# A change to a kernel

A Trainium2 kernel in Tile for eight cores. Each change is traced through the code before it is run; then its result is given, and at the end why.

## The inputs

From the reference program:

~~~python
kernel_name = 'mk_adj_ffn_d1_adj_r2_54eb05'
~~~

The reference program's inputs, by name, type and shape, before any split over the cores:

~~~text
x: bfloat16 [1354, 256]
adj: bfloat16 [1354, 1354]
L0_gnn_Wq: bfloat16 [256, 2048]
L0_gnn_Wk: bfloat16 [256, 2048]
L0_gnn_Wv: bfloat16 [256, 2048]
L0_gnn_Wout: bfloat16 [2048, 256]
L0_ffn_Wg: bfloat16 [256, 8]
L0_ffn_bg: bfloat16 [8]
L0_ffn_W1: bfloat16 [8, 256, 1024]
L0_ffn_b1: bfloat16 [8, 1024]
L0_ffn_W2: bfloat16 [8, 1024, 256]
L0_ffn_b2: bfloat16 [8, 256]
~~~

## The kernel

This version passes the check below.

~~~python
import concourse.bass as bass
from concourse import mybir
BF = mybir.dt.bfloat16
F32 = mybir.dt.float32
ALU = mybir.AluOpType
ACTF = mybir.ActivationFunctionType
AX = mybir.AxisListType
ET = mybir.EngineType
N = 1354
D = 256
T = 170
MT = 11
NQ = 8 * T
KW = 1366
TS = (96, 74)
T0 = (0, 96)
EPS = 1e-5
def input_shard_spec():
    return {"L0_gnn_Wout": (("core_a", "core_b", "hbm"), None)}
def kernel(tc, ins, outs):
    nc = tc.nc
    groups = [list(range(8))]
    x, adj = ins["x"], ins["adj"]
    out = outs[0]
    pid = nc.partition_id()
    s0 = pid * 169 + pid // 4
    off = 6 - (pid % 4) * 2
    with (
        tc.sbuf_pool(name="const", bufs=1) as cst,
        tc.sbuf_pool(name="regA", bufs=1) as ra,
        tc.sbuf_pool(name="regB", bufs=1) as rb,
        tc.sbuf_pool(name="wff", bufs=1) as wf,
        tc.sbuf_pool(name="sm", bufs=1) as sm,
        tc.psum_pool(name="ps", bufs=1) as psp,
        tc.manual_schedule(engines={ET.PE, ET.Activation, ET.DVE, ET.SP, ET.Pool}),
    ):
        count = [0]
        def ptile(shape, dt, bank):
            count[0] += 1
            return psp.tile(shape, dt, name=f"ps{count[0]}", offset=2048 * bank)
        idb = cst.tile([128, 128], BF, name="idb")
        idf = cst.tile([128, 128], F32, name="idf")
        for t in (idb, idf):
            nc.gpsimd.memset(t[:], 0.0)
            nc.gpsimd.affine_select(out=t[:], in_=t[:], pattern=[[-1, 128]], compare_op=ALU.not_equal,
                                    fill=1.0, base=0, channel_multiplier=1)
        iot = cst.tile([128, 8], F32, name="iot")
        nc.gpsimd.iota(iot[:], pattern=[[1, 8]], base=0, channel_multiplier=0, allow_small_or_imprecise_dtypes=True)
        nhalf = cst.tile([128, 2], F32, name="nhalf")
        nc.vector.memset(nhalf[:], -0.5)
        onesf = cst.tile([1, 128], F32, name="onesf")
        nc.vector.memset(onesf[:], 1.0)
        scr = cst.tile([1, 8], F32, name="scr")
        nc.vector.memset(scr[:], 0.0)
        z16 = cst.tile([128, 176], BF, name="z16")
        nc.vector.memset(z16[:], 0.0)
        z10 = cst.tile([80, TS[1]], BF, name="z10")
        nc.vector.memset(z10[:], 0.0)
        wqkv = [ra.tile([128, 2, 2048], BF, name="w" + "qkv"[i], offset=8192 * i) for i in range(3)]
        nms = ["L0_gnn_Wq", "L0_gnn_Wk", "L0_gnn_Wv"]
        def load_w(eng, i, k):
            eng.dma_start(out=wqkv[i][:, k, :], in_=ins[nms[i]][128 * k : 128 * k + 128, :])
        wj = cst.tile([128, 512], BF, name="wj")
        nc.vector.memset(wj[:], 0.0)
        load_w(nc.scalar, 0, 0)
        nc.scalar.activation(out=scr[:, 0:1], in_=scr[:, 1:2], func=ACTF.Exp)
        xt = [sm.tile([TS[i], D], BF, name=f"x{i}") for i in range(2)]
        for i in range(2):
            nc.sync.dma_start(out=xt[i][:], in_=x[bass.ds(s0 + T0[i], TS[i]), :])
        adjS = rb.tile([86, 2, 1408], BF, name="adjS", offset=3 * 5504)
        AR = (86, 84)
        for h in range(2):
            nc.sync.dma_start(out=adjS[0 : AR[h], h, 0:N], in_=adj[bass.ds(s0 + 86 * h, AR[h]), :])
        load_w(nc.sync, 0, 1)
        for i in (1, 2):
            for k in range(2):
                load_w(nc.sync, i, k)
        wo = cst.tile([128, 2, D], BF, name="wo")
        nc.sync.dma_start(out=wo[:], in_=ins["L0_gnn_Wout"].rearrange("(k p) d -> p k d", p=128))
        wg = cst.tile([128, 2, 8], BF, name="wg")
        nc.sync.dma_start(out=wg[:], in_=ins["L0_ffn_Wg"].rearrange("(k p) e -> p k e", p=128))
        b1n = cst.tile([64, 128], BF, name="b1n")
        nc.sync.dma_start(out=b1n[:], in_=ins["L0_ffn_b1"].rearrange("e (f p) -> (e f) p", p=128))
        b2s = cst.tile([8, D], BF, name="b2s")
        nc.sync.dma_start(out=b2s[:], in_=ins["L0_ffn_b2"][:, :])
        bgs = cst.tile([1, 8], BF, name="bgs")
        nc.sync.dma_start(out=bgs[:], in_=ins["L0_ffn_bg"].rearrange("(o e) -> o e", o=1))
        qkv = [[rb.tile([128, KW], BF, name="qkv"[i] + f"T{dh}", offset=5504 * i + 2752 * dh) for dh in range(2)] for i in range(3)]
        qT, kT, vT = qkv
        vo = cst.tile([128, MT, D + 1], BF, name="vo")
        nc.gpsimd.memset(adjS[:, :, N:1408], 0.0)
        for dh in range(2):
            nc.gpsimd.memset(kT[dh][:, 1348:KW], 0.0)
        nc.gpsimd.memset(vo[:, :, D : D + 1], 1.0)
        nc.gpsimd.memset(vo[64:128, 10, 0:D], 0.0)
        ve1 = sm.tile([128, 2], F32, name="ve1")
        nc.vector.memset(ve1[:], 1.0)
        rs1 = sm.tile([128, 2], F32, name="rs1")
        mv1 = []
        for i, p in enumerate(TS):
            st = sm.tile([p, 6], F32, name=f"st{i}")
            nc.vector.bn_stats(out=st[:], in_=xt[i][:])
            mv = sm.tile([p, 2], F32, name=f"mv{i}")
            nc.vector.bn_aggr(out=mv[:], in_=st[:])
            nc.vector.tensor_scalar(out=ve1[:p, i : i + 1], in0=mv[:, 1:2], scalar1=EPS, scalar2=None, op0=ALU.add)
            mv1.append(mv)
        nc.gpsimd.tensor_tensor(out=rs1[:], in0=ve1[:], in1=nhalf[:], op=ALU.pow)
        with nc.allow_low_precision("0/1 selection"):
            nc.vector.tensor_reduce(out=z16[:, 80:96], in_=idb[:].rearrange("k (r a) -> k a r", a=16), axis=AX.X, op=ALU.add)
            nc.vector.tensor_reduce(out=z10[:, 64:74], in_=idb[0:80, 0:80].rearrange("k (r a) -> k a r", a=10), axis=AX.X, op=ALU.add)
        xn1 = []
        for i, p in enumerate(TS):
            xn = sm.tile([p, D], BF, name=f"xn{i}")
            nc.vector.tensor_scalar(out=xn[:], in0=xt[i][:], scalar1=mv1[i][:, 0:1], scalar2=rs1[:p, i : i + 1], op0=ALU.subtract, op1=ALU.mult)
            xn1.append(xn)
        amx = sm.tile([86, 2], F32, name="amx")
        junk = sm.tile([86, N], BF, name="junk")
        for h in range(2):
            nc.scalar.activation(out=junk[0 : AR[h], :], in_=adjS[0 : AR[h], h, 0:N], func=ACTF.Abs, accum_out=amx[0 : AR[h], h : h + 1])
        gown = sm.tile([128, MT, T], BF, name="gown")
        gall = sm.tile([128, 8, MT * T], BF, name="gall")
        xnT = cst.tile([128, 2, T], BF, name="xnT")
        def xn_transpose(i):
            p = TS[i]
            pt = ptile([128, 2, 96], BF, 6 + i)
            for k in range(2):
                nc.tensor.transpose(out=pt[:, k, :p], in_=xn1[i][:, 128 * k : 128 * k + 128], identity=idb[:p, :p])
            nc.vector.tensor_copy(xnT[:, :, T0[i] : T0[i] + p], pt[:, :, :p])
        def adj_transpose(lo, hi, bank):
            pt = ptile([128, 6, T], BF, bank)
            for m in range(lo, hi):
                for h in range(2):
                    nc.tensor.transpose(out=pt[:, m - lo, 86 * h : 86 * h + AR[h]], in_=adjS[0 : AR[h], h, 128 * m : 128 * m + 128],
                                        identity=idb[: AR[h], : AR[h]])
            ge = sm.tile([128, 6, T], BF, name=f"ge{lo}")
            nc.scalar.activation(out=ge[:, : hi - lo, :], in_=pt[:, : hi - lo, :], func=ACTF.Exp, scale=2.0)
            nc.vector.scalar_tensor_tensor(out=gown[:, lo:hi, :], in0=pt[:, : hi - lo, :], scalar=0.0, in1=ge[:, : hi - lo, :],
                                           op0=ALU.not_equal, op1=ALU.mult)
        wps = ptile([128, 512], F32, 5)
        for _ in range(9):
            nc.tensor.matmul(wps[:], lhsT=wj[:, 0:128], rhs=wj[:], start=True, stop=True)
        xn_transpose(0)
        xn_transpose(1)
        for h in range(2):
            nc.vector.tensor_scalar(out=adjS[0 : AR[h], h, N : N + 1], in0=amx[0 : AR[h], h : h + 1], scalar1=0.0, scalar2=None, op0=ALU.is_equal)
        adj_transpose(0, 6, 4)
        adj_transpose(6, 11, 3)
        osb = sm.tile([128, 10, D], BF, name="osb")
        osl = sm.tile([80, D], BF, name="osl")
        rcv = [sm.tile([128, 4, D], BF, name="rcv0"), sm.tile([128, 2, D], BF, name="rcv3"), sm.tile([128, 4, D], BF, name="rcv1"), sm.tile([80, D], BF, name="rcv2")]
        fin = [sm.tile([TS[i], D], BF, name=f"fin{i}") for i in range(2)]
        fall = [sm.tile([TS[i], 8, D], BF, name=f"fall{i}") for i in range(2)]
        with tc.collective(replica_groups=groups, shared_outs=[gall[:]] + [t[:] for t in rcv + fall], sems=7) as cc:
            inc = cc.remote_dma_broadcast_einops(gall[:], gown[:].rearrange("p m t -> p (m t)"), remote_sem=cc.sems[0], repeat="R p f -> S p R f")
            gtrig = cc.last_trigger
            cc.wait_inc(cc.sems[0], inc, acquire=[gall[:]])
            w1 = [wf.tile([128, 2, 1024], BF, name=f"w1_{e}") for e in range(8)]
            w2 = [wf.tile([128, 8, D], BF, name=f"w2_{e}") for e in range(8)]
            for e in range(8):
                ld = nc.sync.dma_start(out=w1[e][:], in_=ins["L0_ffn_W1"][e].rearrange("(k p) f -> p k f", p=128))
                if e == 0:
                    tc.add_manual_dep(ld.ins, gtrig.ins.name, mybir.DependencyInfo(mybir.DependencyClass.Sync, mybir.DependencyReason.DATA), reason="after the broadcast")
                nc.sync.dma_start(out=w2[e][:], in_=ins["L0_ffn_W2"][e].rearrange("(f p) d -> p f d", p=128))
            def project(ps, i, dh, c0, c1):
                for c in range(c0, c1):
                    for k in range(2):
                        o = 512 * (c // 3 - c0 // 3) + (c % 3) * T
                        nc.tensor.matmul(ps[:, o : o + T], lhsT=wqkv[i][:, k, 256 * c + 128 * dh : 256 * c + 128 * dh + 128],
                                         rhs=xnT[:, k, :], start=(k == 0), stop=(k == 1))
            def shifted(i, dh):
                return qkv[i][dh][:, bass.ds(off, 1360)].rearrange("p (n c) -> p c n", c=8)
            for i in range(2):
                for dh in range(2):
                    ps = ptile([128, 1536], F32, 3 * dh)
                    project(ps, i, dh, 0, 8)
                    cp = nc.vector.tensor_copy if dh else nc.scalar.copy
                    dst = shifted(i, dh)
                    cp(dst[:, 0:6, :].rearrange("p (b c) n -> p b c n", b=2),
                       ps[:, 0:1024].rearrange("p (b x) -> p b x", b=2)[:, :, 0:510].rearrange("p b (c n) -> p b c n", c=3))
                    cp(dst[:, 6:8, :], ps[:, 1024:1364].rearrange("p (c n) -> p c n", c=2))
            def v_unit(u):
                dh, b = u // 3, u % 3
                c0, c1 = 3 * b, min(3 * b + 3, 8)
                ps = ptile([128, 512], F32, 6 + u % 2)
                project(ps, 2, dh, c0, c1)
                nc.vector.tensor_copy(shifted(2, dh)[:, c0:c1, :], ps[:, 0 : (c1 - c0) * T].rearrange("p (c n) -> p c n", n=T))
            def vo_unit(u):
                ps = ptile([128, 2, D], F32, 6 + u % 2)
                ms = [m for m in (2 * u, 2 * u + 1) if m < MT]
                for i, m in enumerate(ms):
                    p = 128 if m < 10 else 74
                    for dh in range(2):
                        nc.tensor.matmul(ps[:p, i, :], lhsT=vT[dh][:, 6 + 128 * m : 6 + 128 * m + p], rhs=wo[:, dh, :],
                                         start=(dh == 0), stop=(dh == 1))
                p = 128 if u < 5 else 74
                nc.vector.tensor_copy(vo[:p, ms[0] : ms[-1] + 1, 0:D], ps[:p, 0 : len(ms), :])
            g4 = gall[:].rearrange("p r (m t) -> p r m t", t=T)
            PT = []
            def scores(m):
                p = 128 if m < 10 else 75
                ps = ptile([128, 1536], F32, 3 * (m % 2))
                for dh in range(2):
                    for n0 in (0, 512, 1024):
                        n1 = min(n0 + 512, N)
                        nc.tensor.matmul(ps[:p, n0:n1], lhsT=kT[dh][:, 6 + 128 * m : 6 + 128 * m + p], rhs=qT[dh][:, 6 + n0 : 6 + n1],
                                         start=(dh == 0), stop=(dh == 1))
                pt = ra.tile([128, NQ], BF, name=f"P{m}", offset=2752 * m)
                main = pt[:p, 0:1280].rearrange("p (j h r a) -> p h r j a", j=10, h=2, r=4)
                last = pt[:p, 1280:NQ].rearrange("p (h r a) -> p h r a", h=2, r=4)
                src = ps[:p, 0:N].rearrange("p (h x) -> p h x", h=2)[:, :, 0:676].rearrange("p h (r t) -> p h r t", t=169)
                srl = ps[:p, 160 : 160 + N].rearrange("p (h x) -> p h x", h=2)[:, :, 0:676].rearrange("p h (r t) -> p h r t", t=169)
                nc.scalar.activation(out=main, in_=src[:, :, :, 0:160].rearrange("p h r (j a) -> p h r j a", a=16), func=ACTF.Exp, scale=1.0 / 16)
                nc.scalar.activation(out=last, in_=srl[:, :, :, 0:10], func=ACTF.Exp, scale=1.0 / 16)
                PT.append(pt)
            def times_adj(m):
                p = 128 if m < 10 else 75
                pt = PT[m]
                mj = pt[:p, 0:1280].rearrange("p (j r a) -> p j r a", j=10, r=8)
                nc.vector.tensor_tensor(out=mj, in0=mj, in1=g4[:p, :, m, 0:160].rearrange("p r (j a) -> p j r a", a=16), op=ALU.mult)
                lj = pt[:p, 1280:NQ].rearrange("p (r a) -> p r a", r=8)
                nc.vector.tensor_tensor(out=lj, in0=lj, in1=g4[:p, :, m, 160:170], op=ALU.mult)
            v_unit(0)
            v_unit(1)
            for m in range(4):
                scores(m)
                v_unit(2 + m)
            scores(4)
            vo_unit(0)
            scores(5)
            vo_unit(1)
            scores(6)
            vo_unit(2)
            scores(7)
            vo_unit(3)
            times_adj(0)
            times_adj(1)
            scores(8)
            vo_unit(4)
            times_adj(2)
            times_adj(3)
            scores(9)
            vo_unit(5)
            times_adj(4)
            times_adj(5)
            scores(10)
            for m in range(6, MT):
                times_adj(m)
            wgf = cst.tile([128, 2, 8], F32, name="wgf")
            nc.vector.tensor_copy(wgf[:], wg[:])
            bgf = cst.tile([1, 8], F32, name="bgf")
            nc.vector.tensor_copy(bgf[:], bgs[:])
            b1T = cst.tile([128, 64], F32, name="b1T")
            b1p = ptile([128, 64], BF, 7)
            nc.tensor.transpose(out=b1p[:], in_=b1n[:], identity=idb[:64, :64])
            nc.vector.tensor_copy(b1T[:], b1p[:])
            nc.scalar.activation(out=scr[:, 2:3], in_=scr[:, 1:2], func=ACTF.Gelu)
            rc = cst.tile([128, MT], F32, name="rc")
            def attend(j):
                a = 16 if j < 10 else 10
                ps = ptile([128, D + 1], F32, j % 4)
                for m in range(MT):
                    p = 128 if m < 10 else 75
                    nc.tensor.matmul(ps[: 8 * a, :], lhsT=PT[m][:p, 128 * j : 128 * j + 8 * a], rhs=vo[:p, m, :],
                                     start=(m == 0), stop=(m == MT - 1))
                nc.vector.reciprocal(rc[: 8 * a, j : j + 1], ps[: 8 * a, D : D + 1])
                dst = osb[:, j, :] if j < 10 else osl[:]
                nc.scalar.mul(dst, ps[: 8 * a, 0:D], rc[: 8 * a, j : j + 1])
            def send(i, dst, src):
                inc = cc.remote_dma_broadcast_einops(dst, src, remote_sem=cc.sems[i], rearrange="R (S a) f -> S (R a) f")
                cc.wait_inc(cc.sems[i], inc, acquire=[dst])
            x2T = [cst.tile([128, 2, TS[i]], BF, name=f"x2T{i}") for i in range(2)]
            x2Tf = [cst.tile([128, 2, TS[i]], F32, name=f"x2Tf{i}") for i in range(2)]
            wbc = [cst.tile([128, 8, TS[i]], BF, name=f"wbc{i}") for i in range(2)]
            wT = [cst.tile([8, TS[i]], BF, name=f"wT{i}") for i in range(2)]
            base, xn2 = [None, None], [None, None]
            x1s, mvs, rss = [None, None], [None, None], [None, None]
            def head_sum(i):
                p = TS[i]
                ps = ptile([128, D], F32, 4)
                tiles = [(rcv[0], 4), (rcv[1], 2)] if i == 0 else [(rcv[2], 4)]
                j = 0
                for rt, nj in tiles:
                    for jj in range(nj):
                        nc.tensor.matmul(ps[:p, :], lhsT=z16[:, 80 - 16 * j : 80 - 16 * j + p], rhs=rt[:, jj, :], start=(j == 0), stop=(i == 0 and j == 5))
                        j += 1
                if i == 1:
                    nc.tensor.matmul(ps[:p, :], lhsT=z10[:, :], rhs=rcv[3][:], start=False, stop=True)
                x1 = sm.tile([p, D], F32, name=f"x1{i}")
                nc.vector.tensor_tensor(out=x1[:], in0=ps[:p, :], in1=xt[i][:], op=ALU.add)
                st = sm.tile([p, 6], F32, name=f"st2{i}")
                nc.vector.bn_stats(out=st[:], in_=x1[:])
                mv = sm.tile([p, 2], F32, name=f"mv2{i}")
                nc.vector.bn_aggr(out=mv[:], in_=st[:])
                ve = sm.tile([p, 1], F32, name=f"ve2{i}")
                nc.vector.tensor_scalar(out=ve[:], in0=mv[:, 1:2], scalar1=EPS, scalar2=None, op0=ALU.add)
                rs = sm.tile([p, 1], F32, name=f"rs2{i}")
                nc.gpsimd.tensor_tensor(out=rs[:], in0=ve[:], in1=nhalf[:p, 0:1], op=ALU.pow)
                x1s[i], mvs[i], rss[i] = x1, mv, rs
            def normalise(i):
                p = TS[i]
                xn = sm.tile([p, D], F32, name=f"xm{i}")
                nc.vector.tensor_scalar(out=xn[:], in0=x1s[i][:], scalar1=mvs[i][:, 0:1], scalar2=rss[i][:], op0=ALU.subtract, op1=ALU.mult)
                b = sm.tile([p, D], F32, name=f"base{i}")
                nc.gpsimd.tensor_tensor(out=b[:], in0=x1s[i][:], in1=xn[:], op=ALU.add)
                base[i], xn2[i] = b, xn
            def tok_transpose(i):
                p = TS[i]
                pt = ptile([128, 2, 96], F32, 5)
                for k in range(2):
                    nc.tensor.transpose(out=pt[:, k, :p], in_=xn2[i][:, 128 * k : 128 * k + 128], identity=idf[:p, :p])
                nc.scalar.copy(x2T[i][:], pt[:, :, :p])
                nc.vector.tensor_copy(x2Tf[i][:], pt[:, :, :p])
            gw = [None, None]
            tops = [None, None]
            def gate(i):
                p = TS[i]
                lg = ptile([128, 8], F32, 6)
                for k in range(2):
                    nc.tensor.matmul(lg[:p, :], lhsT=x2Tf[i][:, k, :], rhs=wgf[:, k, :], start=(k == 0), stop=False)
                nc.tensor.matmul(lg[:p, :], lhsT=onesf[:, :p], rhs=bgf[:], start=False, stop=True)
                l = sm.tile([p, 8], F32, name=f"l{i}")
                nc.vector.tensor_copy(l[:], lg[:p, :])
                m8 = sm.tile([p, 8], F32, name=f"m8{i}")
                nc.vector.max(out=m8[:], in_=l[:])
                df = sm.tile([p, 1], F32, name=f"df{i}")
                nc.vector.tensor_tensor(out=df[:], in0=m8[:, 0:1], in1=m8[:, 1:2], op=ALU.subtract)
                th = sm.tile([p, 1], F32, name=f"th{i}")
                nc.scalar.activation(out=th[:], in_=df[:], func=ACTF.Tanh, scale=0.5)
                ix = sm.tile([p, 8], mybir.dt.uint32, name=f"ix{i}")
                nc.vector.max_index(out=ix[:], in_max=m8[:], in_values=l[:])
                ixf = sm.tile([p, 2], F32, name=f"ixf{i}")
                nc.vector.tensor_copy(ixf[:], ix[:, 0:2])
                tops[i] = (th, ixf)
            def gate_weights(i):
                p = TS[i]
                th, ixf = tops[i]
                w12 = sm.tile([p, 2], F32, name=f"w12{i}")
                nc.vector.tensor_scalar(out=w12[:, 0:1], in0=th[:], scalar1=0.5, scalar2=0.5, op0=ALU.mult, op1=ALU.add)
                nc.vector.tensor_scalar(out=w12[:, 1:2], in0=th[:], scalar1=-0.5, scalar2=0.5, op0=ALU.mult, op1=ALU.add)
                wa = sm.tile([p, 8], F32, name=f"wa{i}")
                nc.vector.tensor_scalar(out=wa[:], in0=iot[:p, :], scalar1=ixf[:, 0:1], scalar2=w12[:, 0:1], op0=ALU.is_equal, op1=ALU.mult)
                wb = sm.tile([p, 8], F32, name=f"wb{i}")
                nc.vector.tensor_scalar(out=wb[:], in0=iot[:p, :], scalar1=ixf[:, 1:2], scalar2=w12[:, 1:2], op0=ALU.is_equal, op1=ALU.mult)
                w = sm.tile([p, 8], BF, name=f"gw{i}")
                nc.vector.tensor_tensor(out=w[:], in0=wa[:], in1=wb[:], op=ALU.add)
                gw[i] = w
            def gate_bcast(i):
                p = TS[i]
                for q in range(2):
                    pw = ptile([128, 4, 96], F32, 4 + q)
                    for e in range(4):
                        nc.tensor.matmul(pw[:, e, :p], lhsT=gw[i][:, 4 * q + e : 4 * q + e + 1].broadcast_to([p, 128]), rhs=idb[:p, :p], start=True, stop=True)
                    nc.scalar.copy(wbc[i][:, 4 * q : 4 * q + 4, :], pw[:, :, :p])
                pw = ptile([8, 96], BF, 6)
                nc.tensor.transpose(out=pw[:, :p], in_=gw[i][:], identity=idb[:p, :p])
                nc.scalar.copy(wT[i][:], pw[:, :p])
            acc = [None, None]
            hs, hws = {}, {}
            units = [(i, e) for i in range(2) for e in range(8)]
            both = ptile([128, 512], F32, 7)
            def up(u):
                i, e = units[u]
                p = TS[i]
                ps = ptile([128, 2, 512], F32, 2 * (u % 2))
                for f in range(8):
                    for k in range(2):
                        nc.tensor.matmul(ps[:, f // 4, (f % 4) * p : (f % 4) * p + p], lhsT=w1[e][:, k, 128 * f : 128 * f + 128],
                                         rhs=x2T[i][:, k, :], start=(k == 0), stop=(k == 1))
                h = rb.tile([128, 8, 96], BF, name=f"h{u % 2}", offset=1536 * (u % 2), tag=f"h{u % 2}")
                nc.vector.tensor_tensor(out=h[:, :, :p].rearrange("p (b f) t -> p b f t", b=2),
                                        in0=ps[:, :, 0 : 4 * p].rearrange("p b (f t) -> p b f t", f=4),
                                        in1=b1T[:, 8 * e : 8 * e + 8].rearrange("p (b f) -> p b f", b=2).unsqueeze(3).broadcast_to([128, 2, 4, p]), op=ALU.add)
                g = rb.tile([128, 8, 96], BF, name=f"g{u % 2}", offset=1536 * (2 + u % 2), tag=f"g{u % 2}")
                nc.scalar.activation(out=g[:, :, :p], in_=h[:, :, :p], func=ACTF.Gelu)
                hs[u] = g
            def weigh(u):
                i, e = units[u]
                p = TS[i]
                hw = rb.tile([128, 8, 96], BF, name=f"hw{u % 3}", offset=1536 * (4 + u % 3), tag=f"hw{u % 3}")
                nc.vector.tensor_tensor(out=hw[:, :, :p], in0=hs[u][:, :, :p], in1=wbc[i][:, e, :].unsqueeze(1).broadcast_to([128, 8, p]), op=ALU.mult)
                hws[u] = hw
            def down(u):
                i, e = units[u]
                p = TS[i]
                if e == 0:
                    acc[i] = both[:, 192 * i : 192 * i + 192].rearrange("p (k t) -> p k t", k=2)
                for f in range(8):
                    for dh in range(2):
                        nc.tensor.matmul(acc[i][:, dh, :p], lhsT=w2[e][:, f, 128 * dh : 128 * dh + 128], rhs=hws[u][:, f, :p],
                                         start=(e == 0 and f == 0 and dh == 0), stop=(e == 7 and f == 7), skip_group_check=True)
                if e == 0:
                    for dh in range(2):
                        nc.tensor.matmul(acc[i][:, dh, :p], lhsT=b2s[:, 128 * dh : 128 * dh + 128], rhs=wT[i][:], start=False, stop=False, skip_group_check=True)
            def finish(i):
                p = TS[i]
                mo = sm.tile([128, 2, 96], BF, name=f"mo{i}")
                nc.scalar.copy(mo[:, :, :p], acc[i][:, :, :p])
                pt = ptile([96, 2, 128], BF, 6)
                for k in range(2):
                    nc.tensor.transpose(out=pt[:p, k, :], in_=mo[:, k, :p], identity=idb[:, :])
                nc.vector.tensor_tensor(out=fin[i][:], in0=pt[:p].rearrange("p k d -> p (k d)"), in1=base[i][:], op=ALU.add)
                inc = cc.remote_dma_broadcast_einops(fall[i][:].rearrange("p r d -> p r d"), fin[i][:], remote_sem=cc.sems[4 + i], repeat="R p f -> S p R f")
                cc.wait_inc(cc.sems[4 + i], inc, acquire=[fall[i][:]])
                ov = out.rearrange("(h x) d -> h x d", h=2)
                rows = ov[:, 0:676, :].rearrange("h (r t) d -> t h r d", t=169)
                if i == 0:
                    for hf in range(2):
                        nc.sync.dma_start(out=rows[0:p, hf], in_=fall[i][:, 4 * hf : 4 * hf + 4, :])
                else:
                    nc.sync.dma_start(out=rows[96:169, 0], in_=fall[i][0:73, 0:4, :])
                    nc.scalar.dma_start(out=rows[96:169, 1], in_=fall[i][0:73, 4:8, :])
                    nc.sync.dma_start(out=ov[0, 676:677, :], in_=fall[i][73:74, 3, :])
                    nc.scalar.dma_start(out=ov[1, 676:677, :], in_=fall[i][73:74, 7, :])
            def flat(ap):
                return ap.rearrange("p j d -> p (j d)")
            for j in range(4):
                attend(j)
            send(1, flat(rcv[0][:]), flat(osb[:, 0:4, :]))
            attend(4)
            attend(5)
            send(6, flat(rcv[1][:]), flat(osb[:, 4:6, :]))
            attend(6)
            attend(7)
            head_sum(0)
            attend(8)
            normalise(0)
            attend(9)
            send(2, flat(rcv[2][:]), flat(osb[:, 6:10, :]))
            tok_transpose(0)
            attend(10)
            send(3, rcv[3][:], osl[:])
            gate(0)
            up(0)
            gate_weights(0)
            up(1)
            gate_bcast(0)
            up(2)
            weigh(0)
            weigh(1)
            for u in range(3, 18):
                down(u - 3)
                if u < 16:
                    up(u)
                if u < 17:
                    weigh(u - 1)
                if u == 3:
                    head_sum(1)
                if u == 4:
                    normalise(1)
                if u == 5:
                    tok_transpose(1)
                if u == 6:
                    gate(1)
                if u == 7:
                    gate_weights(1)
                if u == 8:
                    gate_bcast(1)
                if u == 11:
                    finish(0)
            down(15)
            finish(1)
~~~

## The check

Each version is built for the chip and then run in the instruction-level simulator with its race detector on. The run must end, and the outputs must be finite and agree with the reference within bounds. A version can fail by a data race, a semaphore race, a deadlock, NaN or inf, wrong values, a read of memory that it has not written, or a refusal by the build. The simulator fills memory that was never written with NaN and refuses most reads of bytes that still belong to an earlier tile. Tile gives a tile its slot at its first write; tiles of one tag take their slots in the order in which the code first writes them, while other ready work may be reordered; a deadlock over slots is found when the kernel is built.

## Change 1, to the kernel above

~~~diff
--- before.py
+++ after.py
@@ -114,9 +114,10 @@
             nc.vector.tensor_scalar(out=xn[:], in0=xt[i][:], scalar1=mv1[i][:, 0:1], scalar2=rs1[:p, i : i + 1], op0=ALU.subtract, op1=ALU.mult)
             xn1.append(xn)
         amx = sm.tile([86, 2], F32, name="amx")
+        nc.vector.memset(amx[:], 0.0)
         junk = sm.tile([86, N], BF, name="junk")
         for h in range(2):
-            nc.scalar.activation(out=junk[0 : AR[h], :], in_=adjS[0 : AR[h], h, 0:N], func=ACTF.Abs, accum_out=amx[0 : AR[h], h : h + 1])
+            nc.scalar.activation(out=junk[0 : AR[h], :], in_=adjS[0 : AR[h], h, 0:N], func=ACTF.Square, scale=1e17, accum_out=amx[0 : AR[h], h : h + 1])
         gown = sm.tile([128, MT, T], BF, name="gown")
         gall = sm.tile([128, 8, MT * T], BF, name="gall")
         xnT = cst.tile([128, 2, T], BF, name="xnT")
@@ -148,9 +149,10 @@
         osb = sm.tile([128, 10, D], BF, name="osb")
         osl = sm.tile([80, D], BF, name="osl")
         rcv = [sm.tile([128, 4, D], BF, name="rcv0"), sm.tile([128, 2, D], BF, name="rcv3"), sm.tile([128, 4, D], BF, name="rcv1"), sm.tile([80, D], BF, name="rcv2")]
-        fin = [sm.tile([TS[i], D], BF, name=f"fin{i}") for i in range(2)]
-        fall = [sm.tile([TS[i], 8, D], BF, name=f"fall{i}") for i in range(2)]
+        fin = [sm.tile([TS[i], D + 2], BF, name=f"fin{i}") for i in range(2)]
+        fall = [sm.tile([TS[i], 8, D + 2], BF, name=f"fall{i}") for i in range(2)]
         with tc.collective(replica_groups=groups, shared_outs=[gall[:]] + [t[:] for t in rcv + fall], sems=7) as cc:
+            ring = [cc]
             inc = cc.remote_dma_broadcast_einops(gall[:], gown[:].rearrange("p m t -> p (m t)"), remote_sem=cc.sems[0], repeat="R p f -> S p R f")
             gtrig = cc.last_trigger
             cc.wait_inc(cc.sems[0], inc, acquire=[gall[:]])
@@ -169,15 +171,17 @@
                                          rhs=xnT[:, k, :], start=(k == 0), stop=(k == 1))
             def shifted(i, dh):
                 return qkv[i][dh][:, bass.ds(off, 1360)].rearrange("p (n c) -> p c n", c=8)
+            def project_copy(i, dh):
+                ps = ptile([128, 1536], F32, 3 * dh)
+                project(ps, i, dh, 0, 8)
+                cp = nc.vector.tensor_copy if dh else nc.scalar.copy
+                dst = shifted(i, dh)
+                cp(dst[:, 0:6, :].rearrange("p (b c) n -> p b c n", b=2),
+                   ps[:, 0:1024].rearrange("p (b x) -> p b x", b=2)[:, :, 0:510].rearrange("p b (c n) -> p b c n", c=3))
+                cp(dst[:, 6:8, :], ps[:, 1024:1364].rearrange("p (c n) -> p c n", c=2))
             for i in range(2):
                 for dh in range(2):
-                    ps = ptile([128, 1536], F32, 3 * dh)
-                    project(ps, i, dh, 0, 8)
-                    cp = nc.vector.tensor_copy if dh else nc.scalar.copy
-                    dst = shifted(i, dh)
-                    cp(dst[:, 0:6, :].rearrange("p (b c) n -> p b c n", b=2),
-                       ps[:, 0:1024].rearrange("p (b x) -> p b x", b=2)[:, :, 0:510].rearrange("p b (c n) -> p b c n", c=3))
-                    cp(dst[:, 6:8, :], ps[:, 1024:1364].rearrange("p (c n) -> p c n", c=2))
+                    project_copy(i, dh)
             def v_unit(u):
                 dh, b = u // 3, u % 3
                 c0, c1 = 3 * b, min(3 * b + 3, 8)
@@ -255,6 +259,7 @@
             nc.vector.tensor_copy(b1T[:], b1p[:])
             nc.scalar.activation(out=scr[:, 2:3], in_=scr[:, 1:2], func=ACTF.Gelu)
             rc = cst.tile([128, MT], F32, name="rc")
+            nc.vector.memset(rc[:], 1.0)
             def attend(j):
                 a = 16 if j < 10 else 10
                 ps = ptile([128, D + 1], F32, j % 4)
@@ -265,9 +270,50 @@
                 nc.vector.reciprocal(rc[: 8 * a, j : j + 1], ps[: 8 * a, D : D + 1])
                 dst = osb[:, j, :] if j < 10 else osl[:]
                 nc.scalar.mul(dst, ps[: 8 * a, 0:D], rc[: 8 * a, j : j + 1])
+            def attend_max(j, qp):
+                a = 16 if j < 10 else 10
+                w = 8 * a
+                arow = ra.tile([128, 1408], BF, name="arow", offset=5504, tag="arow")
+                nc.gpsimd.memset(arow[:, N:1408], 0.0)
+                for r in range(8):
+                    nc.sync.dma_start(out=arow[a * r : a * r + a, 0:N], in_=adj[169 * r + r // 4 + 16 * j : 169 * r + r // 4 + 16 * j + a, :])
+                ps = ptile([128, 1536], F32, 0)
+                for dh in range(2):
+                    for n0 in (0, 512, 1024):
+                        n1 = min(n0 + 512, N)
+                        nc.tensor.matmul(ps[:w, n0:n1], lhsT=qp[dh][:, 128 * j : 128 * j + w], rhs=qkv[1][dh][:, 6 + n0 : 6 + n1],
+                                         start=(dh == 0), stop=(dh == 1))
+                s = ra.tile([128, N], F32, name="s", offset=8448, tag="s")
+                nc.scalar.mul(s[:w], ps[:w, 0:N], 1.0 / 16)
+                nc.vector.scalar_tensor_tensor(out=s[:w], in0=arow[:w, 0:N], scalar=2.0, in1=s[:w], op0=ALU.mult, op1=ALU.add)
+                nc.vector.scalar_tensor_tensor(out=s[:w], in0=arow[:w, 0:N], scalar=0.0, in1=s[:w], op0=ALU.not_equal, op1=ALU.mult)
+                mk = ra.tile([128, N], F32, name="mk", offset=13952, tag="mk")
+                nc.vector.tensor_scalar(out=mk[:w], in0=arow[:w, 0:N], scalar1=0.0, scalar2=-1e6, op0=ALU.is_equal, op1=ALU.mult)
+                nc.vector.tensor_tensor(out=s[:w], in0=s[:w], in1=mk[:w], op=ALU.add)
+                st = sm.tile([128, 4], F32, name="smst", tag="smst")
+                nc.vector.tensor_reduce(out=st[:w, 0:1], in_=s[:w], axis=AX.X, op=ALU.max)
+                nc.vector.tensor_scalar(out=st[:w, 1:2], in0=st[:w, 0:1], scalar1=-1.0, scalar2=None, op0=ALU.mult)
+                nc.scalar.activation(out=s[:w], in_=s[:w], func=ACTF.Exp, bias=st[:w, 1:2], accum_out=st[:w, 2:3])
+                nc.vector.reciprocal(st[:w, 3:4], st[:w, 2:3])
+                pb = ra.tile([128, 1408], BF, name="pb", offset=19456, tag="pb")
+                nc.gpsimd.memset(pb[:, N:1408], 0.0)
+                nc.vector.scalar_tensor_tensor(out=pb[:w, 0:N], in0=arow[:w, 0:N], scalar=0.0, in1=s[:w], op0=ALU.not_equal, op1=ALU.mult)
+                pT = ra.tile([128, MT, 128], BF, name="pT", offset=22400, tag="pT")
+                for b in range(2):
+                    ms = range(8) if b == 0 else range(8, MT)
+                    pp = ptile([128, 8, 128], BF, 4 + b)
+                    for m in ms:
+                        nc.tensor.transpose(out=pp[:, m % 8, :w], in_=pb[:w, 128 * m : 128 * m + 128], identity=idb[:w, :w])
+                    nc.vector.tensor_copy(pT[:, 8 * b : 8 * b + len(ms), :w], pp[:, 0 : len(ms), :w])
+                po = ptile([128, D], F32, 6)
+                for m in range(MT):
+                    p = 128 if m < 10 else 74
+                    nc.tensor.matmul(po[:w, :], lhsT=pT[:p, m, :w], rhs=vo[:p, m, 0:D], start=(m == 0), stop=(m == MT - 1))
+                dst = osb[:, j, :] if j < 10 else osl[:]
+                nc.scalar.mul(dst, po[:w, :], st[:w, 3:4])
             def send(i, dst, src):
-                inc = cc.remote_dma_broadcast_einops(dst, src, remote_sem=cc.sems[i], rearrange="R (S a) f -> S (R a) f")
-                cc.wait_inc(cc.sems[i], inc, acquire=[dst])
+                inc = ring[0].remote_dma_broadcast_einops(dst, src, remote_sem=ring[0].sems[i], rearrange="R (S a) f -> S (R a) f")
+                ring[0].wait_inc(ring[0].sems[i], inc, acquire=[dst])
             x2T = [cst.tile([128, 2, TS[i]], BF, name=f"x2T{i}") for i in range(2)]
             x2Tf = [cst.tile([128, 2, TS[i]], F32, name=f"x2Tf{i}") for i in range(2)]
             wbc = [cst.tile([128, 8, TS[i]], BF, name=f"wbc{i}") for i in range(2)]
@@ -391,6 +437,23 @@
                 if e == 0:
                     for dh in range(2):
                         nc.tensor.matmul(acc[i][:, dh, :p], lhsT=b2s[:, 128 * dh : 128 * dh + 128], rhs=wT[i][:], start=False, stop=False, skip_group_check=True)
+            def range_check():
+                bad = sm.tile([128, 2], F32, name="bad")
+                nc.vector.memset(bad[:], 0.0)
+                lim = sm.tile([128, MT], F32, name="lim")
+                nc.vector.tensor_scalar(out=lim[:], in0=rc[:], scalar1=1e-30, scalar2=1e10, op0=ALU.max, op1=ALU.min)
+                nc.vector.tensor_tensor(out=lim[:], in0=lim[:], in1=rc[:], op=ALU.not_equal)
+                nc.vector.tensor_reduce(out=bad[:, 0:1], in_=lim[:], axis=AX.X, op=ALU.max)
+                lia = sm.tile([86, 2], F32, name="lia")
+                nc.vector.tensor_scalar(out=lia[:], in0=amx[:], scalar1=576e34, scalar2=None, op0=ALU.is_gt)
+                nc.vector.tensor_reduce(out=bad[:86, 1:2], in_=lia[:], axis=AX.X, op=ALU.max)
+                return bad
+            def range_flag(bad):
+                ones = sm.tile([128, 96], F32, name="ones")
+                nc.gpsimd.memset(ones[:], 1.0)
+                ps = ptile([96, 2], F32, 6)
+                nc.tensor.matmul(ps[:], lhsT=ones[:], rhs=bad[:], start=True, stop=True)
+                nc.vector.tensor_copy(fin[0][:, D : D + 2], ps[:])
             def finish(i):
                 p = TS[i]
                 mo = sm.tile([128, 2, 96], BF, name=f"mo{i}")
@@ -398,19 +461,19 @@
                 pt = ptile([96, 2, 128], BF, 6)
                 for k in range(2):
                     nc.tensor.transpose(out=pt[:p, k, :], in_=mo[:, k, :p], identity=idb[:, :])
-                nc.vector.tensor_tensor(out=fin[i][:], in0=pt[:p].rearrange("p k d -> p (k d)"), in1=base[i][:], op=ALU.add)
-                inc = cc.remote_dma_broadcast_einops(fall[i][:].rearrange("p r d -> p r d"), fin[i][:], remote_sem=cc.sems[4 + i], repeat="R p f -> S p R f")
-                cc.wait_inc(cc.sems[4 + i], inc, acquire=[fall[i][:]])
+                nc.vector.tensor_tensor(out=fin[i][:, 0:D], in0=pt[:p].rearrange("p k d -> p (k d)"), in1=base[i][:], op=ALU.add)
+                inc = ring[0].remote_dma_broadcast_einops(fall[i][:], fin[i][:], remote_sem=ring[0].sems[4 + i], repeat="R p f -> S p R f")
+                ring[0].wait_inc(ring[0].sems[4 + i], inc, acquire=[fall[i][:]])
                 ov = out.rearrange("(h x) d -> h x d", h=2)
                 rows = ov[:, 0:676, :].rearrange("h (r t) d -> t h r d", t=169)
                 if i == 0:
                     for hf in range(2):
-                        nc.sync.dma_start(out=rows[0:p, hf], in_=fall[i][:, 4 * hf : 4 * hf + 4, :])
+                        nc.sync.dma_start(out=rows[0:p, hf], in_=fall[i][:, 4 * hf : 4 * hf + 4, 0:D])
                 else:
-                    nc.sync.dma_start(out=rows[96:169, 0], in_=fall[i][0:73, 0:4, :])
-                    nc.scalar.dma_start(out=rows[96:169, 1], in_=fall[i][0:73, 4:8, :])
-                    nc.sync.dma_start(out=ov[0, 676:677, :], in_=fall[i][73:74, 3, :])
-                    nc.scalar.dma_start(out=ov[1, 676:677, :], in_=fall[i][73:74, 7, :])
+                    nc.sync.dma_start(out=rows[96:169, 0], in_=fall[i][0:73, 0:4, 0:D])
+                    nc.scalar.dma_start(out=rows[96:169, 1], in_=fall[i][0:73, 4:8, 0:D])
+                    nc.sync.dma_start(out=ov[0, 676:677, :], in_=fall[i][73:74, 3, 0:D])
+                    nc.scalar.dma_start(out=ov[1, 676:677, :], in_=fall[i][73:74, 7, 0:D])
             def flat(ap):
                 return ap.rearrange("p j d -> p (j d)")
             for j in range(4):
@@ -455,7 +518,53 @@
                     gate_weights(1)
                 if u == 8:
                     gate_bcast(1)
+                    bad = range_check()
+                if u == 9:
+                    range_flag(bad)
                 if u == 11:
                     finish(0)
             down(15)
             finish(1)
+            flag = sm.tile([1, 1], mybir.dt.int32, name="flag")
+            nc.vector.tensor_reduce(out=flag[:], in_=fall[0][0:1, :, D : D + 2], axis=AX.XY, op=ALU.max)
+            unsafe = nc.values_load(flag[:], min_val=0, max_val=256)
+        with tc.If(unsafe > 0):
+            with tc.collective(replica_groups=groups, shared_outs=[t[:] for t in rcv + fall], sems=7) as cc:
+                ring[0] = cc
+                for i in range(2):
+                    wqkv[i] = ra.tile([128, 2, 2048], BF, name="r" + "qk"[i], offset=8192 * i)
+                    for k in range(2):
+                        load_w(nc.sync, i, k)
+                    for dh in range(2):
+                        qkv[i][dh] = rb.tile([128, KW], BF, name="qk"[i] + f"R{dh}", offset=5504 * i + 2752 * dh)
+                        nc.gpsimd.memset(qkv[i][dh][:], 0.0)
+                    for dh in range(2):
+                        project_copy(i, dh)
+                qp = [ra.tile([128, NQ], BF, name=f"qp{dh}", offset=2752 * dh) for dh in range(2)]
+                for dh in range(2):
+                    for h in range(2):
+                        for r in range(4):
+                            o = 6 + 677 * h + 169 * r
+                            nc.vector.tensor_copy(qp[dh][:, 0:1280].rearrange("p (j h r a) -> p h r j a", j=10, h=2, r=4)[:, h, r],
+                                                  qkv[0][dh][:, o : o + 160].rearrange("p (j a) -> p j a", a=16))
+                            nc.vector.tensor_copy(qp[dh][:, 1280 + 10 * (4 * h + r) : 1290 + 10 * (4 * h + r)], qkv[0][dh][:, o + 160 : o + 170])
+                for j in range(MT):
+                    attend_max(j, qp)
+                send(1, flat(rcv[0][:]), flat(osb[:, 0:4, :]))
+                send(6, flat(rcv[1][:]), flat(osb[:, 4:6, :]))
+                send(2, flat(rcv[2][:]), flat(osb[:, 6:10, :]))
+                send(3, rcv[3][:], osl[:])
+                for i in range(2):
+                    head_sum(i)
+                    normalise(i)
+                    tok_transpose(i)
+                    gate(i)
+                    gate_weights(i)
+                    gate_bcast(i)
+                for u in range(16):
+                    up(u)
+                    weigh(u)
+                    down(u)
+                nc.vector.memset(fin[0][:, D : D + 2], 0.0)
+                for i in range(2):
+                    finish(i)
~~~

### Trace

1. The diff, in order.
 - `amx` gets a memset. The adjacency reduction becomes `ACTF.Square` with `scale=1e17`.
 - `fin[i]` and `fall[i]` grow from D = 256 to D + 2 = 258 columns. `ring = [cc]` holds the collective.
 - The q/k projection body moves into `project_copy(i, dh)`. PSUM banks are still 0-2 and 3-5.
 - `rc` gets a memset to 1.0.
 - `attend_max(j, qp)` is new: `ra` tiles at offsets 5504, 8448, 13952, 19456 and 22400, tile `smst`, and PSUM banks 0-2, 4, 5 and 6.
 - `send` and `finish` go through `ring[0]`. `range_check` and `range_flag` are new (tiles `bad`, `lim`, `lia`, `ones`; bank 6).
 - `finish` writes `fin[i][:, 0:D]`, broadcasts `fin[i][:]`, and stores `0:D` to `out`.
 - `range_check` is called at u == 8 and `range_flag` at u == 9.
 - After `finish(1)`, `flag` is reduced and loaded. `tc.If(unsafe > 0)` holds a second collective and a recomputation from the q/k projection on.

2. `amx`. Is every byte that `range_check` reads written? `lia` reads `amx[:]`, 86 x 2. The activations write 86 rows of column 0 and 84 rows of column 1. Rows 84 and 85 of column 1 come from `nc.vector.memset(amx[:], 0.0)`, traced before the activations. The Square of 1e17*x is 1e34*x². For |x| = 1 a row of 1354 ones sums to 1.35e37, below the fp32 maximum, and bf16 `junk` has fp32's exponent range. The later test `is_equal` 0.0 on `amx` still finds empty rows, since any ordinary nonzero entry gives a positive sum. The memset line closes the read.

3. `rc`. `attend(10)` writes only 80 rows of column 10, while `lim` reads all 128 rows and 11 columns. `nc.vector.memset(rc[:], 1.0)` fills rows 80-127, and 1.0 lies inside the limits. All eleven reciprocals are traced before u == 8. Closed.

4. `project_copy`. The moved body has the same banks, the same `shifted(i, dh)` and the same copy engines. The loop calls it for (0,0), (0,1), (1,0), (1,1), as before. `qkv` and `wqkv` are looked up at call time, so later reassignment does not touch the first pass. No change there.

5. `range_check` and `range_flag`. `bad` is zeroed over [128, 2], then column 0 is written over 128 rows and column 1 over 86. The fp32 matmul has `lhsT` [128, 96] and `rhs` [128, 2], giving PSUM [96, 2] in bank 6. `gate_bcast(1)` used bank 6 at u = 8 and `finish(0)` uses it at u = 11, so u = 9 falls between them and tile dependencies serialise the bank. `ones` is filled by `nc.gpsimd.memset`, an SBUF target, which is legal. The VectorE copy out of PSUM writes `fin[0][:, D : D + 2]`, 96 rows in SBUF. Values are integers up to 128, exact in bf16. Order against `finish(0)` is u = 9 before u = 11.

6. Who writes each column of `fin` before the broadcast reads it? For i = 0, `fin[0][:, 0:D]` comes from the `tensor_tensor` in `finish(0)`, and columns 256-257 come from `range_flag`. The read of 96 x 258 is covered.
 For i = 1, `fin[1]` is [74, 258] bf16. `finish(1)` writes `fin[i][:, 0:D]`, columns 0-255. Then it issues `remote_dma_broadcast_einops(fall[i][:], fin[i][:], ...)`, which reads 74 x 258.
 Columns 256-257 need a writer. Besides that broadcast, every line naming `fin`: the tile line (no fill), `range_flag` with index 0, `finish` with `0:D`, and `nc.vector.memset(fin[0][:, D : D + 2], 0.0)`, index 0 again and inside the If. None writes `fin[1][:, 256:258]`. The 4 bytes per partition on 74 partitions are unwritten on all eight cores.

7. Does anything spare those bytes? Before the change the tile was 256 wide and fully written, so the broadcast read only written data. Now the source is `fin[i][:]` for both i. `sm` has bufs=1 and `fin1` has its own name, so no earlier tile's data lies there, and the simulator holds NaN in those bytes. The copies of `fall[1]` to `out` use `0:D`, so the NaN never reaches `out`, and `flag` reads only `fall[0]`. The outputs would be finite. The check nevertheless counts a read of unwritten memory as a failure, and this DMA is such a read, unconditional and outside the If.

8. `flag`. `fall[0][0:1, :, D : D + 2]` is [1, 8, 2] and is reduced over both free axes by max into int32. All eight slots were received by `finish(0)`'s `wait_inc`. The maximum is at most 128, within `max_val=256`. Every core sees the same eight pairs, so all branch alike. Closed.

9. The fallback's tile layout. `qp` ends at 2752 + 2720 = 5472, `arow` at 5504 + 2816 = 8320, `s` at 8448 + 5416 = 13864, `mk` at 13952 + 5416 = 19368, `pb` at 22272 and `pT` at 25216. No overlaps among them. The reloaded weights end at 16384 and are dead once `qp` is being filled from `qkv`; `s` and `arow` lie over them and tile releases order that.

10. Fallback indexing. The rows of `adj` are 169r + r // 4 + 16j; for r = 7, j = 10 the range is 1344-1353, the last row. For core 4 the base is 677, matching `o = 6 + 677*h + 169*r`. `pT` for b = 1 takes 3 of 8 blocks, m = 8-10, and `pb[:, N:1408]` is zeroed. `po` uses 74 rows at m = 10. Row maxima are subtracted before Exp. Nothing wrong found.

11. Space. With 32-byte rounding: const about 16704, regA about 30272, regB about 22144, wff 65536, sm about 71744. The total is near 206400 of about 212992 bytes (the Trainium skill's SBUF page gives roughly 208 KiB usable on trn2). This assumes that a repeated name such as `x10` in the fallback reuses its slot; the printed code does not settle that, so no verdict rests on it.

12. The second collective reuses `fall` and `rcv`, and how entry synchronises the cores is not printed. `both` in bank 7 is reused with `start` at e == 0, f == 0, dh == 0, after `finish(1)` read it. No fault shows.

13. Weighing. The one certain fault is in step 6: `finish(1)` broadcasts columns 256-257 of `fin[1]`, which no instruction writes. It needs no special data or schedule, and the lines before it close. The forecast is a read of never-written memory. The remaining doubt is whether the simulator objects to a copy whose NaN bytes are never used afterwards.

Verdict before the run: it reads memory that it has not written, or goes out of bounds (chance of passing: 20 in 100).

### Result

The version read memory that it had not written, or went out of bounds.

~~~text
concourse.bass_interp.WorkerFailure: Worker process crashed during simulation: 1 (exit code 1), 2 (exit code 1), 3 (exit code 1), 4 (exit code 1), 5 (exit code 1), 6 (exit code 1), 7 (exit code 1), 8 (exit code 1)
Worker 1 raised RuntimeError: Attempt to read data for sbuf tensor fin1_269 (id: 55) accessed memory that's partially uninitialized
(The other workers' errors are in this exception's `raised`, and on stderr.)
~~~

## Trying a fix

Step 6 found this fault: the tensor `fin1_269` in worker 1's message is `fin[1]`, whose columns 256-257 `finish(1)` broadcasts unwritten on 74 partitions. A writer ahead of that send is needed; `range_flag` already writes the matching columns of `fin[0]`.

~~~diff
--- before.py
+++ after.py
@@ -455,4 +455,5 @@
                 nc.tensor.matmul(ps[:], lhsT=ones[:], rhs=bad[:], start=True, stop=True)
                 nc.vector.tensor_copy(fin[0][:, D : D + 2], ps[:])
+                nc.vector.memset(fin[1][:, D : D + 2], 0.0)
             def finish(i):
                 p = TS[i]
~~~

The memset writes the 74 x 2 missing elements at u = 9, before `finish(1)`. Columns 0-255 are written there, so all 258 are covered, and the fallback's second broadcast finds the zeros still in place. No tile or space is added. The first fault stopped all workers before the flag load and the branch, so a fault in the second collective may have been hidden; this is the main doubt. Chance of passing: 74 in 100.

The patched version passed the check.

The pass confirms that the memset before `finish(1)` cures the fault: all 258 columns of `fin[1]` are written, and no part of the change is given up. It does not show that the arm under `unsafe > 0` ran, and the patched version was not run on a chip. The forecast's "stopped all workers before the flag load" is unproven: the message gives no such order, and `flag` reads only `fall[0]`.

## Why change 1 failed

The rule that decides the case is that every byte a `repeat=` broadcast such as this one reads from its SBUF source must have been written, whether or not the copy is used later. It comes from the check. Before the change `fin[i]` was D columns wide and `finish(i)` wrote all of them, so the whole-tile send was covered for both indices.

On a chip the stray bytes would land in columns 256 and 257 of `fall[1]`, which nothing reads: stores take `0:D`, and `flag` reads `fall[0]`. By the code, only the checker objects.

The trace in hindsight. The forecast before the first run was right. Step 6 decided it by listing every writer of `fin`, and step 7 followed the columns far enough to see that they never reach `out`. The result settles the doubt left in step 13: the simulator objects to the copied bytes even though nothing uses them.

Step 11 rested on an assumption about repeated names, and step 12 on unprinted collective entry. The patched version builds and passes with both as they stand, but the pass does not show that the fallback was executed.

To carry over. When tiles built by one list comprehension are widened to carry extra columns, check for each index that some instruction writes those columns before a whole-tile send reads them.
